# A change to a kernel

A Trainium2 kernel in Tile. Each change is traced through the code before it is run; then its result is given, and at the end why.

## The inputs

From the reference program:

~~~python
kernel_name = 'mk_conv_preact_d2_conv_nchw48_bc757a'
def setup_inputs(seed: int = 0):
    np.random.seed(seed)
    _w = jnp.asarray
    def _rec_inputs():
        import jax
        import jax.numpy as jnp
        _gk = jax.random.key(seed)
        x = -0.0004039 + 1 * jax.random.normal(jax.random.fold_in(_gk, 1), (32, 48, 64, 128), jnp.float32)
        return x
    x = _rec_inputs()
    def _L0_conv_setup():
        import jax, jax.numpy as jnp
        import numpy as np
        B, C, H, W = (32, 48, 64, 128)
        K = 5
        def _conv1d(x, w, b):
            y = jax.lax.conv_general_dilated(x, w, window_strides=(1,), padding=[(2, 2)], dimension_numbers=('NCH', 'OIH', 'NCH'))
            return y + b[None, :, None]
        key = jax.random.key(seed)
        ks = jax.random.split(key, 7)
        s = 0.02
        return {'x': jax.random.normal(ks[0], (B, C, H, W), dtype=jnp.float32), 'down_w': jax.random.normal(ks[1], (C, C, K), dtype=jnp.float32) * s, 'down_b': jax.random.normal(ks[2], (C,), dtype=jnp.float32) * s, 'right_w': jax.random.normal(ks[3], (C, C, K), dtype=jnp.float32) * s, 'right_b': jax.random.normal(ks[4], (C,), dtype=jnp.float32) * s, 'left_w': jax.random.normal(ks[5], (C, C, K), dtype=jnp.float32) * s, 'left_b': jax.random.normal(ks[6], (C,), dtype=jnp.float32) * s}
    _L0_conv_all = _L0_conv_setup()
    _L0_conv_in = {k: v for k, v in _L0_conv_all.items() if k in ('down_w', 'down_b', 'right_w', 'right_b', 'left_w', 'left_b', )}
    del _L0_conv_all
    def _L1_conv_setup():
        import jax, jax.numpy as jnp
        import numpy as np
        B, C, H, W = (32, 48, 64, 128)
        K = 5
        def _conv1d(x, w, b):
            y = jax.lax.conv_general_dilated(x, w, window_strides=(1,), padding=[(2, 2)], dimension_numbers=('NCH', 'OIH', 'NCH'))
            return y + b[None, :, None]
        key = jax.random.key(seed)
        ks = jax.random.split(key, 7)
        s = 0.02
        return {'x': jax.random.normal(ks[0], (B, C, H, W), dtype=jnp.float32), 'down_w': jax.random.normal(ks[1], (C, C, K), dtype=jnp.float32) * s, 'down_b': jax.random.normal(ks[2], (C,), dtype=jnp.float32) * s, 'right_w': jax.random.normal(ks[3], (C, C, K), dtype=jnp.float32) * s, 'right_b': jax.random.normal(ks[4], (C,), dtype=jnp.float32) * s, 'left_w': jax.random.normal(ks[5], (C, C, K), dtype=jnp.float32) * s, 'left_b': jax.random.normal(ks[6], (C,), dtype=jnp.float32) * s}
    _L1_conv_all = _L1_conv_setup()
    _L1_conv_in = {k: v for k, v in _L1_conv_all.items() if k in ('down_w', 'down_b', 'right_w', 'right_b', 'left_w', 'left_b', )}
    del _L1_conv_all
    return {
        "x": x,
        "L0_conv_down_w": _L0_conv_in["down_w"],
        "L0_conv_down_b": _L0_conv_in["down_b"],
        "L0_conv_right_w": _L0_conv_in["right_w"],
        "L0_conv_right_b": _L0_conv_in["right_b"],
        "L0_conv_left_w": _L0_conv_in["left_w"],
        "L0_conv_left_b": _L0_conv_in["left_b"],
        "L1_conv_down_w": _L1_conv_in["down_w"],
        "L1_conv_down_b": _L1_conv_in["down_b"],
        "L1_conv_right_w": _L1_conv_in["right_w"],
        "L1_conv_right_b": _L1_conv_in["right_b"],
        "L1_conv_left_w": _L1_conv_in["left_w"],
        "L1_conv_left_b": _L1_conv_in["left_b"],
    }
~~~

## The kernel

This version passes the check below. Parts that the changes do not touch are left out, as marked.

~~~python
from contextlib import ExitStack
import concourse.bass as bass
import concourse.tile as tile
from concourse import mybir
from concourse._compat import with_exitstack
F32 = mybir.dt.float32
AF = mybir.ActivationFunctionType
ALU = mybir.AluOpType
C = 48
ODD = 64
P = ODD + C
TAPS = 5
GROUPS = 16
GN_EPS = 1e-5
SIDES = (slice(0, C), slice(ODD, ODD + C))
GB = 8
E8 = 8
FULL = 128
NG = E8 * C // FULL
NQ = 4
LOAD = 16
DOWN, RIGHT, LEFT = range(3)
PIECES = (
# ... lines 24 to 34 left out
PRODUCTS = (
# ... lines 36 to 45 left out
PHASES = (
# ... lines 47 to 68 left out
):
    nc = tc.nc
    B, _, H, W = x.shape
    NK = W // E8
    NH = H // E8
    KQ = NK // NQ
    WQ = W // NQ
    N = NK * GB
    RUN = KQ * GB
    LINE = E8 * RUN
    UNIT = NH * LINE
    SLOT = 2 * NG * UNIT
    HALF = H // 2
    NGRP = B // GB
    BN = 512
    NBN = H * W // (2 * BN)
    CHANNEL = H * W * GB
    PAD = 1024
    assert N == FULL and SLOT == NG * HALF * N and SLOT == 6 * UNIT
    cpool = ctx.enter_context(tc.tile_pool(name="cpool", bufs=1))
    stat_pool = ctx.enter_context(tc.tile_pool(name="stat", bufs=1))
    dram = ctx.enter_context(tc.tile_pool(name="dram", bufs=1, space=bass.MemoryType.DRAM))
    ps_step = ctx.enter_context(
        tc.tile_pool(name="ps_step", bufs=1, space=bass.MemoryType.PSUM)
    )
    ps_stat = ctx.enter_context(
        tc.tile_pool(name="ps_stat", bufs=1, space=bass.MemoryType.PSUM)
    )
    def const(shape, name):
        return cpool.tile(shape, F32, tag=name, name=name)
    arena = const([FULL, 3 * SLOT + 4 * UNIT], "arena")
    slot = [arena[:, i * SLOT : (i + 1) * SLOT] for i in range(3)]
    stage = arena[:, 3 * SLOT :].rearrange("p (i n) -> p i n", i=4)
    wt = {k: const([FULL, NG, NG * FULL], f"w{k}") for k in ("down0", "down1", "right", "left")}
    bd = const([FULL, NG, 2, 3], "bd")
    mask_sb = const([P, P], "mask_sb")
    maskp = const([P, NG, FULL], "maskp")
    mask_in = const([FULL, NG, P], "mask_in")
    last = const([FULL, NG * N], "last")
    junk = const([FULL, BN], "junk")
    def kept(name):
        return [
            dram.tile([C, CHANNEL + PAD], F32, tag=f"{name}{g}", name=f"{name}{g}")[:, 0:CHANNEL]
            for g in range(NGRP)
        ]
    source = [kept("xin"), kept("mid")]
    ups = [kept("upa"), kept("upb")]
    taps = [
        [dram.tile([C, TAPS, C], F32, tag=f"taps{i}{j}", name=f"taps{i}{j}") for j in range(3)]
        for i in range(2)
    ]
    spill = [
        dram.tile([2 * NG, FULL, UNIT], F32, tag=f"spill{i}", name=f"spill{i}")
        for i in range(4)
    ]
    def wide_row(t, e, h0, h1):
        t = t.rearrange("c (i a e n) -> e a c i n", i=E8, a=NH, e=E8)[e, h0 // E8]
        return t[:, h0 % E8 : h0 % E8 + h1 - h0]
    def wide_col(t, e, j):
        t = t.rearrange("c (i m n) -> i c m n", i=E8, n=N)[e]
        return t[..., j * RUN : (j + 1) * RUN]
    def by_row(t, e, h0, h1):
        t = t.rearrange("c (i q a e n) -> e a c i q n", i=E8, q=NQ, a=NH, e=E8)[e, h0 // E8]
        return t[:, h0 % E8 : h0 % E8 + h1 - h0].rearrange("c i q n -> c (i q) n")
    def lines(t, h0, h1):
        t = t.rearrange("c (i q a n) -> a c i q n", i=E8, q=NQ, a=NH)[h0 // E8]
        return t[:, h0 % E8 : h0 % E8 + h1 - h0].rearrange("c i q n -> c (i q) n")
    def by_col(t, e, j):
        return t.rearrange("c (i q n) -> i q c n", i=E8, q=NQ)[e, j]
    def dma(dst, src, queue=None):
        (queue or nc.sync).dma_start(dst, src)
    tail = {}
    def in_order(fn, *args):
        traced = nc.cur_bb.bb.instructions
        n = len(traced)
        fn(*args)
        for ins in traced[n:]:
            if ins.engine in tail:
                tc.add_manual_dep(
                    ins,
                    tail[ins.engine].name,
                    mybir.DependencyInfo(
                        mybir.DependencyClass.NoSync, mybir.DependencyReason.DATA
                    ),
                    reason="in_order",
                )
            tail[ins.engine] = ins
    def pieces(o):
        return [(e, c0, c1, p0) for e, c0, c1, g, p0 in PIECES if g == o]
    coeffs = {}
    def slots(k):
        return (0, 1, 2) if k % 2 == 0 else (2, 1, 0)
    def load_weights(key: str, layer: int, way: int, queue, eng):
        t = taps[layer][way]
        for j in range(TAPS):
            d, si = divmod(TAPS - 1 - j, 2)
            dma(t[:, j], w[SIDES[si], layer, way, d, SIDES[0]], queue)
        eng.memset(wt[key], 0.0)
        for e, c0, c1, i, p0 in PIECES:
            to = C * (e - TAPS // 2) - FULL * (i - 1)
            dma(
                wt[key][p0 : p0 + c1 - c0, i, to : to + TAPS * C],
                t[c0:c1].rearrange("c k m -> c (k m)"),
                queue,
            )
    def load_constants(queue):
        for e, c0, c1, o, p0 in PIECES:
            dma(bd[p0 : p0 + c1 - c0, o], bias[c0:c1], queue)
            dma(mask_in[p0 : p0 + c1 - c0, o], mask[c0:c1], queue)
        dma(mask_sb, mask, queue)
        for e, c0, c1, o, p0 in PIECES:
            nc.gpsimd.tensor_copy(maskp[:, o, p0 : p0 + c1 - c0], mask_sb[:, c0:c1])
        nc.gpsimd.tensor_scalar(mask_in, mask_in, 2.0 / E8, None, ALU.mult)
    def stat_tile(shape, name, key):
        return stat_pool.tile(shape, F32, tag=name, name=f"{name}_{key}")
    def scaling(key, layer, g, averages, masks):
        n = len(masks)
        yield from averages(key)
        mean_p, var_p = averages.result
        def average(ps, rhs):
            for i in range(n):
                nc.tensor.matmul(ps, masks[i], rhs[:, i], start=i == 0, stop=i == n - 1)
        def expand(ps, rhs):
            for o in range(NG):
                nc.tensor.matmul(ps[:, o], maskp[:, o], rhs, start=True, stop=True)
        def small(name):
            return stat_tile([FULL, NG, GB], name, key)
        ps = ps_stat.tile([FULL, 2 * NG + 2, GB], F32, tag="ps_stat", name=f"ps_{key}")
        average(ps[0:P, 0], mean_p)
        yield
        mean_c = stat_tile([P, GB], "mean_c", key)
        nc.vector.tensor_copy(mean_c, ps[0:P, 0])
        yield
        expand(ps[:, 1 : 1 + NG], mean_c)
        yield
        mean = small("mean")
        nc.vector.tensor_copy(mean, ps[:, 1 : 1 + NG])
        at = mean if n > 1 else mean_c.unsqueeze(1)
        np_ = FULL if n > 1 else P
        dev = small("dev")[0:np_, 0:n]
        nc.vector.tensor_tensor(dev, mean_p, at, ALU.subtract)
        nc.vector.tensor_tensor(dev, dev, dev, ALU.mult)
        nc.vector.tensor_tensor(dev, dev, var_p, ALU.add)
        yield
        average(ps[0:P, 1 + NG], dev)
        yield
        var_c = stat_tile([P, GB], "var_c", key)
        nc.vector.tensor_copy(var_c, ps[0:P, 1 + NG])
        yield
        expand(ps[:, 2 + NG :], var_c)
        yield
        var = small("var")
        nc.vector.tensor_scalar(var, ps[:, 2 + NG :], GN_EPS, None, ALU.add)
        std = small("std")
        nc.scalar.activation(std, var, AF.Sqrt)
        yield
        yield
        r0 = small("r0")
        nc.vector.reciprocal(r0, std)
        t0 = small("t0")
        nc.vector.tensor_tensor(t0, var, r0, ALU.mult)
        nc.vector.tensor_tensor(t0, t0, r0, ALU.mult)
        yield
        nc.vector.tensor_scalar(t0, t0, -0.5, 1.5, ALU.mult, ALU.add)
        scale, offset = (
            stat_pool.tile(
                [FULL, NG, GB], F32, tag=f"{t}{layer}{g}", name=f"{t}{layer}{g}"
            )
            for t in ("scale", "offset")
        )
        nc.vector.tensor_tensor(scale, r0, t0, ALU.mult)
        nc.vector.scalar_tensor_tensor(offset, mean, -1.0, scale, ALU.mult, ALU.mult)
        coeffs[layer, g] = scale, offset
    class InputStats:
        def __init__(self, key, nv):
            self.nv = nv
            self.st = stat_tile([P, GB, NBN * 6], "bn", key)
            if nv < GB:
                self.sum, self.neg, self.dev2 = (
                    stat_tile([P, GB - nv, NBN], f"{n}_x", key) for n in ("sum", "neg", "dev2")
                )
        def take(self, i, nat, b):
            for n in range(nat.shape[-1] // BN):
                at = slice(6 * (i + n), 6 * (i + n + 1))
                nc.vector.bn_stats(self.st[:, b, at], nat[:, b, n * BN : (n + 1) * BN])
        def take_others(self, i, nat):
            k = nat.shape[-1] // BN
            for square in (False, True):
                for b in range(self.nv, GB):
                    for n in range(k):
# ... lines 259 to 305 left out
        def __init__(self, key):
            self.st = stat_tile([FULL, NG * GB, NQ * 6], "bn", key)
        def take(self, j, g, nat, b):
            view = nat.rearrange("p (n b) -> p b n", b=GB)
            nc.vector.bn_stats(self.st[:, g * GB + b, 6 * j : 6 * (j + 1)], view[:, b])
        def __call__(self, key):
            mv = stat_tile([FULL, NG, GB, 2], "mv_r", key)
            for g in range(NG):
                for b in range(GB):
                    nc.vector.bn_aggr(mv[:, g, b], self.st[:, g * GB + b])
                yield
            self.result = mv[:, :, :, 0], mv[:, :, :, 1]
    class ResultStatsA:
        def __init__(self, key):
            self.sum, self.neg, self.dev2 = (
                stat_tile([FULL, NG * GB, NQ], n, key) for n in ("sum", "neg", "dev2")
            )
        def take(self, j, g, nat):
            n = UNIT // GB
            view = nat.rearrange("p (n b) -> p b n", b=GB)
            at = slice(g * GB, (g + 1) * GB)
            for b in range(GB):
                i = g * GB + b
                nc.scalar.activation(
                    junk[:, 0:n], view[:, b], AF.Identity, accum_out=self.sum[:, i, j : j + 1]
                )
            nc.scalar.mul(self.neg[:, at, j], self.sum[:, at, j], -1.0 / n)
            for b in range(GB):
                i = g * GB + b
                nc.scalar.activation(
                    junk[:, 0:n],
                    view[:, b],
                    AF.Square,
                    bias=self.neg[:, i, j : j + 1],
                    accum_out=self.dev2[:, i, j : j + 1],
                )
# ... lines 342 to 361 left out
    x_masks = [mask_sb]
    r_masks = [mask_in[:, g] for g in range(NG)]
    def take_in(g, h0, nat):
        n = nat.shape[-1] // W
        for s in range(2):
            h = h0 + s * n
            if n < E8:
                dma(
                    nat[SIDES[s]],
                    x[g * GB : (g + 1) * GB, :, h : h + n].rearrange("b c h w -> c b (h w)"),
                )
            else:
                for b in range(GB):
                    take_batch(g, b, h, s, nat)
    def take_batch(g, b, h, s, nat):
        n = nat.shape[-1] // W
        dma(nat[SIDES[s], b], x[g * GB + b, :, h : h + n].rearrange("c h w -> c (h w)"))
    def permute(nat, r0, perm, engines):
        rows = perm.shape[-1] // (W * GB)
        src = nat.rearrange("p b (r q k e) -> p r q e k b", q=NQ, k=KQ, e=E8)
        dst = perm.rearrange("p (r q e k b) -> p r q e k b", r=rows, q=NQ, e=E8, b=GB)
        for i in range(rows * NQ):
            r, q = divmod(i, NQ)
            nc.gpsimd.tensor_copy(dst[:, r, q], src[:, r0 + r, q])
    def put_out(g, h, perm, stride):
        n = perm.shape[-1] // (W * GB)
        for s in range(2):
            dma(
                lines(source[0][g], h + s * stride, h + s * stride + n),
                perm[SIDES[s]].rearrange("p (m n) -> p m n", n=LINE),
            )
    def permute_wide(nat, r, perm, engines):
        src = nat.rearrange("p b (r k e) -> p r e k b", k=NK, e=E8)
        dst = perm.rearrange("p (e k b) -> p e k b", e=E8, b=GB)
        for i in range(NQ):
            eng = engines[i * len(engines) // NQ]
            copy = eng.copy if eng is nc.scalar else eng.tensor_copy
            e = slice(i * E8 // NQ, (i + 1) * E8 // NQ)
            copy(dst[:, e], src[:, r, e])
    def put_out_wide(g, h, perm, stride):
        for s in range(2):
            a, i = divmod(h + s * stride, E8)
            n = (i * NH + a) * W * GB
            dma(source[0][g][:, n : n + W * GB], perm[SIDES[s]])
    def row_views(k):
        return [slot[i].rearrange("p (o h n) -> p o h n", o=NG, h=HALF) for i in slots(k)]
    def row(k, h):
        return row_views(k)[h // HALF][:, :, h % HALF]
    def move_rows(k, h0, h1, to_dram, both=False):
        _, layer, g = PHASES[k]
        view = row_views(k)[h0 // HALF]
        t = (ups if to_dram else source)[layer][g]
        wide = not to_dram and (layer, g) == (0, 0)
        queues = [nc.sync, nc.scalar] if both else [nc.sync]
        for h in range(h0, h1, E8):
            end = min(h1, h + E8)
            for o in range(NG):
                for i, (e, c0, c1, p0) in enumerate(pieces(o)):
                    here = view[p0 : p0 + c1 - c0, o, h % HALF : h % HALF + end - h]
                    if wide:
                        dma(here, wide_row(t, e, h, end)[c0:c1])
                        continue
                    here = here.rearrange("p h (q n) -> p (h q) n", q=NQ)
                    there = by_row(t, e, h, end)[c0:c1]
                    if to_dram:
                        dma(there, here, queues[i % len(queues)])
                    else:
                        dma(here, there)
    def scale_rows(k, h0, h1):
        _, layer, g = PHASES[k]
        scale, offset = coeffs[layer, g]
        view = row_views(k)[h0 // HALF][:, :, h0 % HALF : h0 % HALF + h1 - h0]
        view = view.rearrange("p o h (k b) -> p o b h k", b=GB)
        for b in range(GB):
            for o in range(NG):
                args = view[:, o, b], scale[:, o, b : b + 1], offset[:, o, b : b + 1]
                if k == h0 == 0 and o:
                    nc.vector.tensor_scalar(args[0], *args, ALU.mult, ALU.add)
                else:
                    nc.scalar.activation(
                        args[0], args[0], AF.Identity, bias=args[2], scale=args[1]
                    )
    UNITS = [(g, half) for g in range(NG) for half in range(2)]
    def quarter(k, j):
        return slot[slots(k)[j % 3]].rearrange("p (o s n) -> p s o n", s=2, o=NG)
    def load_unit(k, j, i, a0=0, a1=NH, both=False):
        _, layer, pair = PHASES[k]
        o, half = UNITS[i]
        part = slice(a0 * LINE, a1 * LINE)
        queues = [nc.sync, nc.scalar] if both else [nc.sync]
        for n, (e, c0, c1, p0) in enumerate(pieces(o)):
            dma(
                quarter(k, j)[p0 : p0 + c1 - c0, half, o, part],
                by_col(ups[layer][2 * pair + half], e, j)[c0:c1, part],
                queues[n % len(queues)],
            )
    def spill_unit(k, i, back):
        _, layer, pair = PHASES[k]
        o, half = UNITS[i]
        here, there = quarter(k, 0)[:, half, o], spill[2 * layer + pair][i]
        if back:
            dma(here, there)
        else:
            dma(there, here)
    HH = NH // 2
    def load_residual(k, j, i, nat):
        _, layer, pair = PHASES[k]
# ... lines 469 to 480 left out
        view = nat.rearrange("p (s n) -> p s n", s=2)
        part = slice(r * HH * LINE, (r + 1) * HH * LINE)
        for e, c0, c1, p0 in pieces(o):
# ... lines 484 to 488 left out
    def add_residual(k, j, i, nat):
        o, half = UNITS[i]
        unit = quarter(k, j)[:, half, o]
        nc.gpsimd.tensor_tensor(unit, unit, nat, ALU.add)
    def keep_result(k, j, i):
        _, layer, pair = PHASES[k]
        o, half = UNITS[i]
        for e, c0, c1, p0 in pieces(o):
            dma(
                by_col(source[1][2 * pair + half], e, j)[c0:c1],
                quarter(k, j)[p0 : p0 + c1 - c0, half, o],
            )
    def add_permuted(k, j, i, nat, perm, engines):
        o, r = divmod(i, 2)
        res = quarter(k, j)[:, :, o].rearrange(
            "p s (a e k b) -> p a s b k e", a=NH, e=E8, b=GB
        )[:, r * HH : (r + 1) * HH]
        inp = nat.rearrange("p (s a e k b) -> p a s b k e", s=2, a=HH, e=E8, b=GB)
        dst = perm.rearrange("p (a s b k e) -> p a s b k e", a=HH, s=2, b=GB, e=E8)
        for a in range(HH):
            for s in range(2):
                engines[(2 * a + s) % len(engines)].tensor_tensor(
                    dst[:, a, s], res[:, a, s], inp[:, a, s], ALU.add
                )
    def store_result(k, j, i, perm, both=False):
        pair = PHASES[k][2]
        o, r = divmod(i, 2)
        both = out[2 * pair * GB : 2 * (pair + 1) * GB]
        dst = both.rearrange("b c (a e) w -> e a c b w", e=E8)[..., j * WQ : (j + 1) * WQ]
        src = perm.rearrange("p (a b n) -> p a b n", a=HH, b=2 * GB)
        queues = [nc.sync, nc.scalar] if both else [nc.sync]
        for a in range(HH):
            for e, c0, c1, p0 in pieces(o):
                to = queues[a % len(queues)]
                dma(dst[e, r * HH + a, c0:c1], src[p0 : p0 + c1 - c0, a], to)
    def step(key, weights, b_at, src, inp, dst, whole, part):
        ps = [
            ps_step.tile([FULL, N], F32, tag=f"step{o}", name=f"step{o}_{key}")
            for o in range(NG)
        ]
        left = [sum(1 for p in PRODUCTS if p[1] == o) for o in range(NG)]
        seen = [0] * NG
        for i, o, s in PRODUCTS:
            seen[o] += 1
            nc.tensor.matmul(
                part(whole(ps[o]), -s),
                weights[:, i, FULL * (o - NG * s - i + 1) : FULL * (o - NG * s - i + 2)],
                part(src(i), s),
                start=seen[o] == 1,
                stop=seen[o] == left[o],
            )
            if seen[o] == left[o]:
                layer, way = b_at
                nc.vector.scalar_tensor_tensor(
                    dst(o),
                    whole(ps[o]),
                    bd[:, o, layer, way : way + 1],
                    inp(o),
                    ALU.add,
                    ALU.add,
                )
    def row_step(k, h, prev, inp, name):
        _, layer, g = PHASES[k]
        def part(t, s):
            return t[:, max(0, s) * GB : N + min(0, s) * GB]
# ... lines 554 to 562 left out
        )
    def col_step(k, way, v0, v1):
        _, layer, pair = PHASES[k]
        def col(v):
            kb, e = divmod(v, E8)
            j, kk = divmod(kb, KQ)
            view = slot[slots(k)[j % 3]].rearrange(
                "p (o m e k b) -> p o e k m b", o=NG, e=E8, k=KQ, b=GB
            )
            return lambda o: view[:, o, e, kk]
        def part(t, s):
            t = t.rearrange("p (s a) b -> p s a b", s=2)
            return t[:, :, max(0, s) : NH + min(0, s)] if s else t
# ... lines 576 to 599 left out
    agenda = []
    def at(t, fn, *args):
        agenda.append((t, len(agenda), fn, args))
    def spread(t, gen, every):
        def go(t):
            if next(gen, "end") != "end":
                at(t + every, go, t + every)
                agenda.sort(key=lambda a: a[:2])
        at(t, go, t)
    def plan_input(g, t0, every, work, lag, nats, perms):
        stats = InputStats(f"x{g}", GB // 2)
        rows = nats[0].shape[-1] // W
        ahead, pieces_of = len(nats), rows * W // BN
        per = rows * W * GB // perms[0].shape[-1]
        for j in range(H // (2 * rows)):
            t = t0 + every * j
            nat = nats[j % ahead]
            if j == 0:
                for i in range(ahead):
                    at(t - 16 + 8 * i, take_in, g, 2 * rows * i, nats[i])
            for i in range(per):
                perm, r = perms[i % len(perms)], i * rows // per
                at(t + i * work / per, permute, nat, r, perm, None)
                at(t + i * work / per + 4, put_out, g, 2 * rows * j + r, perm, rows)
            for b in range(stats.nv):
                at(t + lag + 1.25 * b, stats.take, pieces_of * j, nat, b)
            at(t + lag, stats.take_others, pieces_of * j, nat)
            if j + ahead < H // (2 * rows):
                free = t + max(work, lag + 1.25 * stats.nv)
                at(free, take_in, g, 2 * rows * (j + ahead), nat)
        spread(t + work + lag, scaling(f"x{g}", 0, g, stats, x_masks), 1)
    def plan_rows(k, t0, prev):
        follow = PHASES[k + 1][0] == "cols" and follows(k + 1)
        for h0 in range(0, H, LOAD):
            if k == 0:
                break
            first = {"cols": -28, "rows": -44}[prev]
            t = t0 + h0 + (first if k > 1 else -34 if h0 < HALF else -30)
            at(t, move_rows, k, h0, h0 + LOAD, False)
            at(t + 15, scale_rows, k, h0, h0 + LOAD)
        cuts = list(range(0, H + 1, E8))
        if follow:
            cuts = [0, 1, 4] + cuts[1:]
        for h0, h1 in zip(cuts, cuts[1:]):
            t = t0 + 2 * (H - 1) - h0 + (24 if k == 0 else 0)
            at(t, move_rows, k, h0, h1, True, follow and h0 == 0)
        at(
            t0 + H - 1,
            nc.gpsimd.tensor_copy,
            last.rearrange("p (o n) -> p o n", o=NG),
            row(k, H - 1),
        )
    def follows(k):
        _, layer, pair = PHASES[k]
        return PHASES[k - 1] == ("rows", layer, 2 * pair + 1)
    def plan_cols(k, t0, prev):
        _, layer, pair = PHASES[k]
        n = 2 * NG
        after = prev == "cols"
        for i in range(n):
            if follows(k) and UNITS[i][1] == 1:
                at(t0 - 13 + i, load_unit, k, 0, i, 2, NH)
                at(t0 - 6 + i / n, load_unit, k, 0, i, 1, 2)
                at(t0, load_unit, k, 0, i, 0, 1, True)
                at(t0 + 1.5, load_unit, k, 1, i)
            else:
                at(t0 - (30 if after else 70) + 2 * i, load_unit, k, 0, i)
                at(t0 - (-3 if after else 24) + 2 * i, load_unit, k, 1, i)
            at(t0 + (38 if after else 8) + 2 * i, load_unit, k, 2, i)
            at(t0 + 33 + 2 * i, spill_unit, k, i, False)
            at(t0 + 50 + 2 * i, load_unit, k, 3, i)
        final = k == len(PHASES) - 1
        left = t0 + W - 1
        end = left + W - 1
        for i in range(n):
            at(left + 64 + 2 * i, spill_unit, k, i, True)
# ... lines 676 to 681 left out
        stats = None
        if layer == 0:
            stats = ResultStatsV(f"r{2 * pair}"), ResultStatsA(f"r{2 * pair + 1}")
        tiles = [stage[:, i] for i in range(4)]
        nats, perms = (tiles, None) if layer == 0 else (tiles[0:2], tiles[2:4])
        ahead = len(nats)
# ... lines 688 to 715 left out
    def last_tiles(k):
        s = slot[slots(k)[2]].rearrange("p (i n) -> p i n", i=2 * NG)
        return [s[:, i] for i in range(2 * NG)]
    def last_loads(k):
        for i, nat in enumerate(last_tiles(k)):
            load_residual(k, 0, i, nat)
    def last_results(k):
        for i, nat in enumerate(last_tiles(k)):
            perm = stage[:, i % 4]
            add_permuted(k, 0, i, nat, perm, [nc.vector, nc.gpsimd, nc.vector])
            store_result(k, 0, i, perm, True)
    starts = [0]
    for kind, *_ in PHASES:
        starts.append(starts[-1] + 2 * ((H if kind == "rows" else W) - 1))
    for k, (kind, layer, _) in enumerate(PHASES):
        (plan_rows if kind == "rows" else plan_cols)(k, starts[k], PHASES[k - 1][0])
    def wide_nat(i0, n):
        return arena[0:P, i0 : i0 + GB * n * W].rearrange("p (b m) -> p b m", b=GB)
    tiles = [stage[0:P, i] for i in range(4)]
    nats = [wide_nat(2 * SLOT + i * UNIT * 4, 8) for i in range(2)]
    plan_input(1, starts[0] + 36, 11, 11, 4, nats, tiles[2:4])
    nats = [wide_nat(3 * SLOT, 4)]
    plan_input(2, starts[2] + 9, 14.5, 6, 5, nats, tiles[2:4])
    plan_input(3, starts[3] + 60, 15, 6, 5, nats, tiles[2:4])
    def more_weights(key, layer, way):
        load_weights(key, layer, way, nc.sync, nc.gpsimd)
    at(starts[1] + 20, more_weights, "right", 0, RIGHT)
    at(starts[1] + 24, more_weights, "left", 0, LEFT)
    at(starts[3] + 10, more_weights, "down1", 1, DOWN)
    at(starts[8] - W + 11, more_weights, "right", 1, RIGHT)
    at(starts[8] + 10, more_weights, "left", 1, LEFT)
    def first_group():
        load_weights("down0", 0, DOWN, nc.scalar, nc.gpsimd)
        rows = HALF // 2
        parts = [wide_nat(SLOT + i * 2 * HALF * N * 2, rows) for i in range(2)]
        for i in range(2):
            for b in range(GB):
                (nc.vector if b % 2 else nc.gpsimd).memset(parts[i][32:64, b], 0.0)
        load_constants(nc.scalar)
        def take(i, b):
            for s in range(2):
                take_batch(0, b, i * HALF + s * rows, s, parts[i])
        stats = InputStats("x0", GB)
        spare = [wt[key].rearrange("p i n -> p (i n)") for key in ("down1", "right", "left")]
        perms = [t[0:P, 0 : W * GB] for t in spare]
        perms += [row_views(0)[0][0:P, o, 24:32].rearrange("p h n -> p (h n)") for o in range(NG)]
        def permute_rows(i, r0, r1):
            for r in range(r0, r1):
                ring = perms if i == 0 else perms[0:3]
                engines = [nc.gpsimd, nc.scalar] if i == 0 else [nc.gpsimd]
                permute_wide(parts[i], r, ring[r % len(ring)], engines)
        def put_rows(i, r0, r1):
            for r in range(r0, r1):
                ring = perms if i == 0 else perms[0:3]
                put_out_wide(0, i * HALF + r, ring[r % len(ring)], rows)
        for b in range(GB):
            take(0, b)
        for b in range(4):
            take(1, b)
        for b in range(GB):
            stats.take(0, parts[0], b)
        permute_rows(0, 0, 6)
        put_rows(0, 0, 6)
        for b in range(4, GB):
            take(1, b)
        for b in range(GB):
            stats.take(NBN // 2, parts[1], b)
        permute_rows(0, 6, 8)
        put_rows(0, 6, 8)
        move_rows(0, 0, 8, False)
        for r in range(8, 16, 4):
            permute_rows(0, r, r + 4)
            put_rows(0, r, r + 4)
        move_rows(0, 8, 16, False)
        for _ in scaling("x0", 0, 0, stats, x_masks):
            pass
        scale_rows(0, 0, 8)
        move_rows(0, 16, 32, False)
        scale_rows(0, 8, 16)
        for r in range(16):
            permute_rows(1, r, r + 1)
            put_rows(1, r, r + 1)
        scale_rows(0, 16, 32)
        move_rows(0, 32, 48, False)
    in_order(first_group)
    at(starts[0] + 23, move_rows, 0, 48, 64, False)
    at(starts[0] + 14, scale_rows, 0, 32, 48)
    at(starts[0] + 32, scale_rows, 0, 48, 64)
    agenda.sort(key=lambda a: a[:2])
    done = 0
    def catch_up(t):
        while agenda and agenda[0][0] <= t:
            _, _, fn, args = agenda.pop(0)
            in_order(fn, *args)
    for k in range(len(PHASES)):
        for one in scans(k):
            catch_up(done)
            in_order(one)
            done += 1
    catch_up(float("inf"))
_WAYS = ("down", "right", "left")
# ... lines 817 to 819 left out
    for layer in range(2):
        for way, name in enumerate(_WAYS):
# ... lines 822 to 831 left out
def _group_mask(np):
    group = np.full(P, -1)
    for s in SIDES:
        group[s] = np.arange(C) // (C // GROUPS)
    same = (group[:, None] == group[None, :]) & (group[:, None] >= 0)
    return np.where(same, np.float32(GROUPS / (2 * C)), np.float32(0))
def kernel(**inputs):
# ... lines 839 to 845 left out
    args = [
        nc.dram_tensor(name, a.shape, mybir.dt.from_np(a.dtype), kind="ExternalInput").ap()
        for name, a in arrays.items()
    ]
    args.append(nc.dram_tensor("out_0", x.shape, F32, kind="ExternalOutput").ap())
# ... lines 851 to 855 left out
~~~

## The check

Each version is built for the chip and then run in the instruction-level simulator with its race detector on. The run must end, and the outputs must be finite and agree with the reference within bounds. A version can fail by a data race, a semaphore race, a deadlock, NaN or inf, wrong values, a read of memory that it has not written, or a refusal by the build. The simulator fills memory that was never written with NaN and refuses most reads of bytes that still belong to an earlier tile. Tile gives a tile its slot at its first write; tiles of one tag take their slots in the order in which the code first writes them, while other ready work may be reordered; a deadlock over slots is found when the kernel is built. The race detector takes semaphore waits and drains, with what follows from them, as order. Queue order serves between TensorE's matmuls and transposes, except in the row-tile case below; on another engine it does not order a compute instruction's write after an earlier compute instruction's read, whatever the distance. It also counts as data races, when nothing orders them, two engines on one PSUM bank and 32-partition quadrant, reads included; two matmuls from different row tiles of one tiling mode into one bank and quadrant; and two Pool instructions in which different Q7 cores both read or both write the same 16 partitions, the cores being counted from each operand's start partition. A wait on an engine's compute instruction covers its earlier compute instructions. Most reads of SBUF or PSUM bytes last written under another tensor's name are refused, padding included.

## Change 1, to the kernel above

~~~diff
--- before.py
+++ after.py
@@ -91,6 +91,9 @@
     ps_step = ctx.enter_context(
         tc.tile_pool(name="ps_step", bufs=1, space=bass.MemoryType.PSUM)
     )
+    ps_rows = ctx.enter_context(
+        tc.tile_pool(name="ps_rows", bufs=1, space=bass.MemoryType.PSUM)
+    )
     ps_stat = ctx.enter_context(
         tc.tile_pool(name="ps_stat", bufs=1, space=bass.MemoryType.PSUM)
     )
@@ -135,8 +138,8 @@
         return t[:, h0 % E8 : h0 % E8 + h1 - h0].rearrange("c i q n -> c (i q) n")
     def by_col(t, e, j):
         return t.rearrange("c (i q n) -> i q c n", i=E8, q=NQ)[e, j]
-    def dma(dst, src, queue=None):
-        (queue or nc.sync).dma_start(dst, src)
+    def dma(dst, src):
+        nc.sync.dma_start(dst, src)
     tail = {}
     def in_order(fn, *args):
         traced = nc.cur_bb.bb.instructions
@@ -158,24 +161,24 @@
     coeffs = {}
     def slots(k):
         return (0, 1, 2) if k % 2 == 0 else (2, 1, 0)
-    def load_weights(key: str, layer: int, way: int, queue, eng):
+    def load_weights(key: str, layer: int, way: int, dma=dma):
         t = taps[layer][way]
         for j in range(TAPS):
             d, si = divmod(TAPS - 1 - j, 2)
-            dma(t[:, j], w[SIDES[si], layer, way, d, SIDES[0]], queue)
-        eng.memset(wt[key], 0.0)
+            dma(t[:, j], w[SIDES[si], layer, way, d, SIDES[0]])
+        nc.gpsimd.memset(wt[key], 0.0)
         for e, c0, c1, i, p0 in PIECES:
             to = C * (e - TAPS // 2) - FULL * (i - 1)
             dma(
                 wt[key][p0 : p0 + c1 - c0, i, to : to + TAPS * C],
                 t[c0:c1].rearrange("c k m -> c (k m)"),
-                queue,
             )
-    def load_constants(queue):
+    def load_constants(dma):
+        dma(mask_sb, mask)
         for e, c0, c1, o, p0 in PIECES:
-            dma(bd[p0 : p0 + c1 - c0, o], bias[c0:c1], queue)
-            dma(mask_in[p0 : p0 + c1 - c0, o], mask[c0:c1], queue)
-        dma(mask_sb, mask, queue)
+            dma(bd[p0 : p0 + c1 - c0, o], bias[c0:c1])
+            dma(mask_in[p0 : p0 + c1 - c0, o], mask[c0:c1])
+    def spread_masks():
         for e, c0, c1, o, p0 in PIECES:
             nc.gpsimd.tensor_copy(maskp[:, o, p0 : p0 + c1 - c0], mask_sb[:, c0:c1])
         nc.gpsimd.tensor_scalar(mask_in, mask_in, 2.0 / E8, None, ALU.mult)
@@ -205,7 +208,8 @@
         nc.vector.tensor_copy(mean, ps[:, 1 : 1 + NG])
         at = mean if n > 1 else mean_c.unsqueeze(1)
         np_ = FULL if n > 1 else P
-        dev = small("dev")[0:np_, 0:n]
+        spare = small("dev")
+        dev = spare[0:np_, 0:n]
         nc.vector.tensor_tensor(dev, mean_p, at, ALU.subtract)
         nc.vector.tensor_tensor(dev, dev, dev, ALU.mult)
         nc.vector.tensor_tensor(dev, dev, var_p, ALU.add)
@@ -223,9 +227,9 @@
         nc.scalar.activation(std, var, AF.Sqrt)
         yield
         yield
-        r0 = small("r0")
+        r0 = std
         nc.vector.reciprocal(r0, std)
-        t0 = small("t0")
+        t0 = spare
         nc.vector.tensor_tensor(t0, var, r0, ALU.mult)
         nc.vector.tensor_tensor(t0, t0, r0, ALU.mult)
         yield
@@ -242,7 +246,7 @@
     class InputStats:
         def __init__(self, key, nv):
             self.nv = nv
-            self.st = stat_tile([P, GB, NBN * 6], "bn", key)
+            self.st = stat_tile([P, nv, NBN * 6], "bn" if nv == GB else "bn_x", key)
             if nv < GB:
                 self.sum, self.neg, self.dev2 = (
                     stat_tile([P, GB - nv, NBN], f"{n}_x", key) for n in ("sum", "neg", "dev2")
@@ -407,16 +411,15 @@
         return [slot[i].rearrange("p (o h n) -> p o h n", o=NG, h=HALF) for i in slots(k)]
     def row(k, h):
         return row_views(k)[h // HALF][:, :, h % HALF]
-    def move_rows(k, h0, h1, to_dram, both=False):
+    def move_rows(k, h0, h1, to_dram):
         _, layer, g = PHASES[k]
         view = row_views(k)[h0 // HALF]
         t = (ups if to_dram else source)[layer][g]
         wide = not to_dram and (layer, g) == (0, 0)
-        queues = [nc.sync, nc.scalar] if both else [nc.sync]
         for h in range(h0, h1, E8):
             end = min(h1, h + E8)
             for o in range(NG):
-                for i, (e, c0, c1, p0) in enumerate(pieces(o)):
+                for e, c0, c1, p0 in pieces(o):
                     here = view[p0 : p0 + c1 - c0, o, h % HALF : h % HALF + end - h]
                     if wide:
                         dma(here, wide_row(t, e, h, end)[c0:c1])
@@ -424,7 +427,7 @@
                     here = here.rearrange("p h (q n) -> p (h q) n", q=NQ)
                     there = by_row(t, e, h, end)[c0:c1]
                     if to_dram:
-                        dma(there, here, queues[i % len(queues)])
+                        dma(there, here)
                     else:
                         dma(here, there)
     def scale_rows(k, h0, h1):
@@ -435,25 +438,27 @@
         for b in range(GB):
             for o in range(NG):
                 args = view[:, o, b], scale[:, o, b : b + 1], offset[:, o, b : b + 1]
-                if k == h0 == 0 and o:
-                    nc.vector.tensor_scalar(args[0], *args, ALU.mult, ALU.add)
-                else:
-                    nc.scalar.activation(
-                        args[0], args[0], AF.Identity, bias=args[2], scale=args[1]
-                    )
+                nc.scalar.activation(
+                    args[0], args[0], AF.Identity, bias=args[2], scale=args[1]
+                )
+    def scale_at_once(k, h0, h1, eng):
+        _, layer, g = PHASES[k]
+        view = row_views(k)[h0 // HALF][:, :, h0 % HALF : h0 % HALF + h1 - h0]
+        view = view.rearrange("p o h (k b) -> p o (h k) b", b=GB)
+        for t, op in zip(coeffs[layer, g], (ALU.mult, ALU.add)):
+            t = t.unsqueeze(2).to_broadcast([FULL, NG, (h1 - h0) * NK, GB])
+            eng.tensor_tensor(view, view, t, op)
     UNITS = [(g, half) for g in range(NG) for half in range(2)]
     def quarter(k, j):
         return slot[slots(k)[j % 3]].rearrange("p (o s n) -> p s o n", s=2, o=NG)
-    def load_unit(k, j, i, a0=0, a1=NH, both=False):
+    def load_unit(k, j, i, a0=0, a1=NH):
         _, layer, pair = PHASES[k]
         o, half = UNITS[i]
         part = slice(a0 * LINE, a1 * LINE)
-        queues = [nc.sync, nc.scalar] if both else [nc.sync]
-        for n, (e, c0, c1, p0) in enumerate(pieces(o)):
+        for e, c0, c1, p0 in pieces(o):
             dma(
                 quarter(k, j)[p0 : p0 + c1 - c0, half, o, part],
                 by_col(ups[layer][2 * pair + half], e, j)[c0:c1, part],
-                queues[n % len(queues)],
             )
     def spill_unit(k, i, back):
         _, layer, pair = PHASES[k]
@@ -510,17 +515,15 @@
                 engines[(2 * a + s) % len(engines)].tensor_tensor(
                     dst[:, a, s], res[:, a, s], inp[:, a, s], ALU.add
                 )
-    def store_result(k, j, i, perm, both=False):
+    def store_result(k, j, i, perm):
         pair = PHASES[k][2]
         o, r = divmod(i, 2)
         both = out[2 * pair * GB : 2 * (pair + 1) * GB]
         dst = both.rearrange("b c (a e) w -> e a c b w", e=E8)[..., j * WQ : (j + 1) * WQ]
         src = perm.rearrange("p (a b n) -> p a b n", a=HH, b=2 * GB)
-        queues = [nc.sync, nc.scalar] if both else [nc.sync]
         for a in range(HH):
             for e, c0, c1, p0 in pieces(o):
-                to = queues[a % len(queues)]
-                dma(dst[e, r * HH + a, c0:c1], src[p0 : p0 + c1 - c0, a], to)
+                dma(dst[e, r * HH + a, c0:c1], src[p0 : p0 + c1 - c0, a])
     def step(key, weights, b_at, src, inp, dst, whole, part):
         ps = [
             ps_step.tile([FULL, N], F32, tag=f"step{o}", name=f"step{o}_{key}")
@@ -606,17 +609,15 @@
                 at(t + every, go, t + every)
                 agenda.sort(key=lambda a: a[:2])
         at(t, go, t)
-    def plan_input(g, t0, every, work, lag, nats, perms):
+    def plan_input(g, times, work, lag, nats, perms):
         stats = InputStats(f"x{g}", GB // 2)
         rows = nats[0].shape[-1] // W
         ahead, pieces_of = len(nats), rows * W // BN
         per = rows * W * GB // perms[0].shape[-1]
-        for j in range(H // (2 * rows)):
-            t = t0 + every * j
+        for j, t in enumerate(times):
             nat = nats[j % ahead]
-            if j == 0:
-                for i in range(ahead):
-                    at(t - 16 + 8 * i, take_in, g, 2 * rows * i, nats[i])
+            if j == 0 and g > 1:
+                at(t - 7, take_in, g, 0, nat)
             for i in range(per):
                 perm, r = perms[i % len(perms)], i * rows // per
                 at(t + i * work / per, permute, nat, r, perm, None)
@@ -624,25 +625,32 @@
             for b in range(stats.nv):
                 at(t + lag + 1.25 * b, stats.take, pieces_of * j, nat, b)
             at(t + lag, stats.take_others, pieces_of * j, nat)
-            if j + ahead < H // (2 * rows):
+            if j + ahead < len(times):
                 free = t + max(work, lag + 1.25 * stats.nv)
                 at(free, take_in, g, 2 * rows * (j + ahead), nat)
         spread(t + work + lag, scaling(f"x{g}", 0, g, stats, x_masks), 1)
     def plan_rows(k, t0, prev):
-        follow = PHASES[k + 1][0] == "cols" and follows(k + 1)
-        for h0 in range(0, H, LOAD):
-            if k == 0:
-                break
-            first = {"cols": -28, "rows": -44}[prev]
-            t = t0 + h0 + (first if k > 1 else -34 if h0 < HALF else -30)
-            at(t, move_rows, k, h0, h0 + LOAD, False)
-            at(t + 15, scale_rows, k, h0, h0 + LOAD)
+        if k == 1:
+            ahead, scaled = (-34, -18, 2, 18), (-14, -2, 17, 33)
+        elif prev == "cols":
+            ahead, scaled = (-28, -12, 4, 20), (-13, 3, 19, 35)
+        else:
+            ahead, scaled = (-54, -43, 0, 11), (-22, -8, 16, 30)
+        if k:
+            for i in range(4):
+                at(t0 + ahead[i], move_rows, k, i * LOAD, (i + 1) * LOAD, False)
+                at(t0 + scaled[i], scale_rows, k, i * LOAD, (i + 1) * LOAD)
         cuts = list(range(0, H + 1, E8))
-        if follow:
+        following = PHASES[k + 1][0] == "cols"
+        if following and follows(k + 1):
             cuts = [0, 1, 4] + cuts[1:]
         for h0, h1 in zip(cuts, cuts[1:]):
-            t = t0 + 2 * (H - 1) - h0 + (24 if k == 0 else 0)
-            at(t, move_rows, k, h0, h1, True, follow and h0 == 0)
+            t = t0 + 2 * (H - 1) - h0
+            if k == 0:
+                t += 24
+            elif not following:
+                t = t0 + 92 + 5 * (H - h1) / E8 + (34 if h1 <= HALF else 0)
+            at(t, move_rows, k, h0, h1, True)
         at(
             t0 + H - 1,
             nc.gpsimd.tensor_copy,
@@ -660,7 +668,7 @@
             if follows(k) and UNITS[i][1] == 1:
                 at(t0 - 13 + i, load_unit, k, 0, i, 2, NH)
                 at(t0 - 6 + i / n, load_unit, k, 0, i, 1, 2)
-                at(t0, load_unit, k, 0, i, 0, 1, True)
+                at(t0, load_unit, k, 0, i, 0, 1)
                 at(t0 + 1.5, load_unit, k, 1, i)
             else:
                 at(t0 - (30 if after else 70) + 2 * i, load_unit, k, 0, i)
@@ -723,7 +731,7 @@
         for i, nat in enumerate(last_tiles(k)):
             perm = stage[:, i % 4]
             add_permuted(k, 0, i, nat, perm, [nc.vector, nc.gpsimd, nc.vector])
-            store_result(k, 0, i, perm, True)
+            store_result(k, 0, i, perm)
     starts = [0]
     for kind, *_ in PHASES:
         starts.append(starts[-1] + 2 * ((H if kind == "rows" else W) - 1))
@@ -732,75 +740,124 @@
     def wide_nat(i0, n):
         return arena[0:P, i0 : i0 + GB * n * W].rearrange("p (b m) -> p b m", b=GB)
     tiles = [stage[0:P, i] for i in range(4)]
-    nats = [wide_nat(2 * SLOT + i * UNIT * 4, 8) for i in range(2)]
-    plan_input(1, starts[0] + 36, 11, 11, 4, nats, tiles[2:4])
+    nats1 = [wide_nat(2 * SLOT + i * UNIT * 4, 8) for i in range(2)]
+    plan_input(1, [starts[0] + 38 + 13 * j for j in range(4)], 11, 5, nats1, tiles[2:4])
     nats = [wide_nat(3 * SLOT, 4)]
-    plan_input(2, starts[2] + 9, 14.5, 6, 5, nats, tiles[2:4])
-    plan_input(3, starts[3] + 60, 15, 6, 5, nats, tiles[2:4])
+    times = [starts[2] + 9 + 14.5 * j for j in range(8)]
+    plan_input(2, times, 6, 5, nats, tiles[2:4])
+    times = [t + 15 * j for t in (starts[3] + 42, starts[4] + 24) for j in range(4)]
+    plan_input(3, times, 6, 7, nats, tiles[2:4])
     def more_weights(key, layer, way):
-        load_weights(key, layer, way, nc.sync, nc.gpsimd)
+        load_weights(key, layer, way)
     at(starts[1] + 20, more_weights, "right", 0, RIGHT)
     at(starts[1] + 24, more_weights, "left", 0, LEFT)
     at(starts[3] + 10, more_weights, "down1", 1, DOWN)
     at(starts[8] - W + 11, more_weights, "right", 1, RIGHT)
     at(starts[8] + 10, more_weights, "left", 1, LEFT)
     def first_group():
-        load_weights("down0", 0, DOWN, nc.scalar, nc.gpsimd)
+        later = []
+        def hold(dst, src):
+            later.append((dst, src))
+        def let_go(n):
+            for _ in range(min(n, len(later))):
+                dma(*later.pop(0))
+        spare = {k: wt[k].rearrange("p i n -> p (i n)") for k in ("down1", "right", "left")}
+        to_row = [spare["right"][0:C, i * FULL : (i + 1) * FULL] for i in range(9)]
+        to_row += [spare["left"][0:C, 0:FULL]]
+        one = last[0:C, 0 : C + 1]
+        nc.vector.memset(one, 0.0)
+        nc.vector.memset(spare["right"], 0.0)
+        nc.vector.memset(spare["left"], 0.0)
+        ident = dram.tile([C, C + 1], F32, tag="ident", name="ident")
+        dma(ident, one)
+        nc.vector.memset(one[:, 0:1], 1.0)
+        dma(ident[:, 0:1], one[:, 0:1])
+        square = ident.rearrange("c n -> (c n)")[0 : C * C].rearrange("(c n) -> c n", n=C)
+        for m, (e, c0, c1, o, p0) in zip(to_row, PIECES):
+            hold(m[c0:c1, p0 : p0 + c1 - c0], square[c0:c1, c0:c1])
         rows = HALF // 2
         parts = [wide_nat(SLOT + i * 2 * HALF * N * 2, rows) for i in range(2)]
         for i in range(2):
             for b in range(GB):
                 (nc.vector if b % 2 else nc.gpsimd).memset(parts[i][32:64, b], 0.0)
-        load_constants(nc.scalar)
+        load_weights("down0", 0, DOWN, hold)
+        load_constants(hold)
         def take(i, b):
             for s in range(2):
                 take_batch(0, b, i * HALF + s * rows, s, parts[i])
         stats = InputStats("x0", GB)
-        spare = [wt[key].rearrange("p i n -> p (i n)") for key in ("down1", "right", "left")]
-        perms = [t[0:P, 0 : W * GB] for t in spare]
+        perms = [spare["down1"][0:P, 0 : W * GB]]
         perms += [row_views(0)[0][0:P, o, 24:32].rearrange("p h n -> p (h n)") for o in range(NG)]
+        more = [spare[k][0:P, 0 : W * GB] for k in ("down1", "right", "left")]
         def permute_rows(i, r0, r1):
             for r in range(r0, r1):
-                ring = perms if i == 0 else perms[0:3]
-                engines = [nc.gpsimd, nc.scalar] if i == 0 else [nc.gpsimd]
+                ring = more if i else perms
+                engines = [nc.gpsimd] if i else [nc.gpsimd, nc.scalar] if r < 8 else [nc.scalar]
                 permute_wide(parts[i], r, ring[r % len(ring)], engines)
         def put_rows(i, r0, r1):
             for r in range(r0, r1):
-                ring = perms if i == 0 else perms[0:3]
+                ring = more if i else perms
                 put_out_wide(0, i * HALF + r, ring[r % len(ring)], rows)
+        def rows_by_product(h0, n):
+            src = parts[0][0:C].rearrange("p b (r k e) -> p e r k b", k=NK, e=E8)
+            for o in range(NG):
+                ps = ps_rows.tile([FULL, n * N], F32, tag=f"rows{o}", name=f"rows{o}_{h0}")
+                mine = [(e, m) for m, (e, _, _, g, _) in zip(to_row, PIECES) if g == o]
+                for i, (e, m) in enumerate(mine):
+                    nc.tensor.matmul(
+                        ps.rearrange("p (r k b) -> p r k b", r=n, b=GB),
+                        m,
+                        src[:, e, h0 : h0 + n],
+                        start=i == 0,
+                        stop=i == len(mine) - 1,
+                    )
+                nc.scalar.copy(
+                    row_views(0)[0][:, o, h0 : h0 + n],
+                    ps.rearrange("p (r n) -> p r n", n=N),
+                )
         for b in range(GB):
             take(0, b)
+            let_go(4 if b > 1 else 0)
         for b in range(4):
             take(1, b)
+            let_go(5)
         for b in range(GB):
             stats.take(0, parts[0], b)
-        permute_rows(0, 0, 6)
-        put_rows(0, 0, 6)
+        for r in range(4):
+            permute_rows(0, r, r + 1)
+            rows_by_product(4 * r, 4)
+        put_rows(0, 0, 4)
         for b in range(4, GB):
             take(1, b)
+            let_go(5)
+        spread_masks()
         for b in range(GB):
             stats.take(NBN // 2, parts[1], b)
-        permute_rows(0, 6, 8)
-        put_rows(0, 6, 8)
-        move_rows(0, 0, 8, False)
-        for r in range(8, 16, 4):
+        permute_rows(0, 4, 8)
+        put_rows(0, 4, 8)
+        move_rows(0, 16, 24, False)
+        for _ in scaling("x0", 0, 0, stats, x_masks):
+            pass
+        scale_at_once(0, 0, 4, nc.vector)
+        scale_at_once(0, 4, 8, nc.gpsimd)
+        scale_rows(0, 8, 16)
+        for r in (8, 12):
             permute_rows(0, r, r + 4)
             put_rows(0, r, r + 4)
-        move_rows(0, 8, 16, False)
-        for _ in scaling("x0", 0, 0, stats, x_masks):
-            pass
-        scale_rows(0, 0, 8)
-        move_rows(0, 16, 32, False)
-        scale_rows(0, 8, 16)
+        move_rows(0, 24, 32, False)
+        scale_rows(0, 16, 24)
         for r in range(16):
             permute_rows(1, r, r + 1)
             put_rows(1, r, r + 1)
-        scale_rows(0, 16, 32)
+        scale_rows(0, 24, 32)
         move_rows(0, 32, 48, False)
+        scale_rows(0, 32, 40)
+        take_in(1, 0, nats1[0])
     in_order(first_group)
-    at(starts[0] + 23, move_rows, 0, 48, 64, False)
-    at(starts[0] + 14, scale_rows, 0, 32, 48)
-    at(starts[0] + 32, scale_rows, 0, 48, 64)
+    at(starts[0] + 10, scale_rows, 0, 40, 48)
+    at(starts[0] + 20, move_rows, 0, 48, 64, False)
+    at(starts[0] + 22, take_in, 1, 16, nats1[1])
+    at(starts[0] + 34, scale_rows, 0, 48, 64)
     agenda.sort(key=lambda a: a[:2])
     done = 0
     def catch_up(t):
~~~

### Trace

Step 1. The diff in order.
- New pool `ps_rows`, tags `rows0..2`, bufs=1.
- `dma` loses its queue. `load_weights` and `load_constants` take a DMA function, and `spread_masks` is split out.
- `scaling`: `r0` becomes `std`, and `t0` becomes the `dev` tile.
- `InputStats.st` becomes `[P, nv, 48]`, tag `bn_x` when nv=4.
- `move_rows`, `load_unit` and `store_result` lose `both`. `scale_rows` is ScalarE only, and `scale_at_once` is new.
- `plan_input` takes `times`; `plan_rows` gets new load, scale and store times.
- `first_group`: identity in DRAM, held DMAs, rows 0..15 by matmul, a ring of four scratch rows, an early `take_in` for group 1.

Step 2. PSUM. NG=3, N=128. `ps_rows.tile([FULL, n * N]...)` with n=4 is 512 fp32, 2048 bytes, exactly one bank. Banks: 3 (step) + 3 (rows) + 1 (stat) = 7 of 8. The Trainium skill's PSUM page limits one matmul output to one bank of 512 fp32; this meets it.

Step 3. Does SBUF still fit? SLOT=12288 and UNIT=2048, so the arena is 45056 x 4 = 180224 bytes. Weights are 4 x 4608 = 18432. The small constants are 72 (96 if padded to 32) + 448 + 1536 + 1344 + 1536 + 2048. The pool is 205664. Statistics: `bn` 2304 (the result form is larger), `bn_x` 768, three `_x` tiles 384, `sum/neg/dev2` 1152, `mv_r` 192, 16 coefficient tiles 1536, mean, dev, var and std 384, and two `_c` tiles 64: 6784. The sum is 212448 against about 212,800, so about 400 bytes remain for tiles in the hidden `__call__`. A `[P, GB, 2]` aggregate would be 64 bytes. The lines are left out, so the total is not fully formed; nothing printed exceeds it.

Step 4. Identity. `one` is `last[0:48, 0:49]`, zeroed, sent to `ident`, then column 0 is set to 1 and sent again. Flat positions r*49 hold ones. Viewed as 48 x 48, r*49 = r*48 + r, so the diagonal is one, up to 47*49 = 2303. Both writes cover the `ident` tile before `square` is read, and Tile orders write, overwrite and read of that tile. `last` is fully written later by its `tensor_copy`, before the row scan's use.

Step 5. Are all held DMAs released before their readers? Eight blocks of 48 channels cut at 128 and 256 give 10 pieces. Held: 10 + (5+10) + (1+20) = 46. `let_go(4 if b > 1 else 0)` releases 24, the next four `let_go(5)` release 20 (44), and the first trip of the third loop releases the last 2. The 10 `to_row` copies are first out, well before the products. Tap writes precede tap reads in the list. `spread_masks()` stands after the third loop, and `memset(wt[key])` is traced before any held copy into it. That closes.

Step 6. Product. For e, `m` is `[48,128]`, `src[:, e, h0:h0+4]` is `[48,4,16,8]`, and the output view is `[128,4,16,8]`. SBUF operands start at partition 0. The zero memsets of `right` and `left` precede the identity blocks, so unlisted entries are zero. Each output partition gets one channel, once: group 0 takes e=0, e=1 and channels 0..31 of e=2, filling 48+48+32 = 128. `parts[0]` side 0 holds rows 0..15, so h0 = 0, 4, 8, 12 write rows 0..15 of slot 0 in (k b) order, the layout that `wide_row` would load. `start=i == 0` opens each group in its own bank.

Step 7. Can `rows0_4` deadlock on its single slot? Its first matmul waits for the earlier `nc.scalar.copy`, which is traced earlier. ScalarE's chain before it holds only permutes and earlier copies. Trace order is itself a valid order, so no cycle forms.

Step 8. Scratch ring: `down1` and rows 24..31 of each o in slot 0, four buffers of 1024 elements. Rows 0..3 are permuted, then put; 4..7 likewise, then 8..11 and 12..15. Product rows stop at 15 and `move_rows(0, 16, 24)` stops below 24. `move_rows(0, 24, 32)` follows every put from the ring. Rows 16..23 need r=0..7, put before that move. For part 1 the ring becomes `more`, after the last product has read `right` and `left`.

Step 9. `scale_at_once(0, 0, 4, nc.vector)`: the view is `[128,3,64,8]`, with h stride 128 = 16*8, so (h k) merges. The coefficient `[128,3,8]` unsqueezes at 2 and broadcasts to that shape. SBUF operands are legal on VectorE and GpSimd. `scaling("x0")` is exhausted before it. Every row of 0..63 is scaled once: 0-4, 4-8, 8-16, 16-24, 24-32, 32-40, 40-48 (t=10), 48-64 (t=34, loaded at 20). Each comes before the scan reaches it.

Step 10. Do the reused statistics tiles collide between keys? `dev` now lives until `scale`, and `std` too. A following key writes `mean` before either, and `mean` was already held until `offset`, which ends the earlier key. The longer lives add no cycle. `average(ps[0:P, 1 + NG], dev)` is read before `t0` overwrites the tile, and Tile tracks that. `t0` is written over all 128 partitions before it is read. `take` touches only b < nv.

Step 11. Group 1 input. `nats1` covers 24576..40960; slot 1 ends at 24576. `take_in(1, 0, nats1[0])` follows all of part 1's permutes. Pad partitions 48..63 there keep the zeros of the parts' memsets. Trips start at 38, 51, 64, 77. Last put: 77+8.25+4 = 89.25, before `move_rows(1, 0, 16)` at 92. Coefficients: scaling starts at 93 and has 10 printed yields, against a use at 112, leaving room for 8 yields in the hidden `__call__`.

Step 12. Group 3 is read at `starts[3]+35` instead of +44, and its permutes into `stage` start at +42 instead of +60. Whether an earlier column phase still needs `stage` then lies in left-out `plan_cols` lines. Within the group, each nat is last used at +10.75, refilled at +12 and used again at +15 at the earliest.

Step 13. Row stores when rows follow. Rows 56..63 are final by t0+70 and stored at +92; rows 32..39 are final at +94, stored at +107; rows 0..7 final at +126, stored at +161. The next phase loads the shared middle slot at its 0, which is t0+126, after +107. The first slot is next loaded no earlier than a column load at t0+182. For phase 1, phase 0 stores row 32's block at 118, and the middle slot loads at 128.

Step 14. Weighing. No printed line yields a fault. The remaining doubts are the about 400 bytes, the hidden yields and the hidden use of `stage`; none can be counted as a finding. The riskiest new access is the matmul read of `to_row`, closed by the `spare` memsets and the `let_go` counts. The forecast is that the version will pass.

Verdict before the run: it passes the check (chance of passing: 80 in 100).

### Result

The version passed the check. It also gave the right result on a Trainium2 chip.

## Why change 1 passed

A near version deadlocked:

~~~text
DeadlockException: Deadlock detected!
Tile bn_x3_125 (needed by I-11038, InstBNStats from kernel.py::256) is waiting for a slot of tag 'bn' of pool 'stat' (bufs=1); all of that tag's slots are held by bn_r0_109.
If the tiles on a line above must be live at the same time, raise bufs= for their tag or give some of them another tag.
  line 907, in kernel: with tile.TileContext(nc) as tc:
~~~

From that version to this one:

~~~diff
--- before.py
+++ after.py
@@ -209,5 +209,6 @@
         at = mean if n > 1 else mean_c.unsqueeze(1)
         np_ = FULL if n > 1 else P
-        dev = small("dev")[0:np_, 0:n]
+        spare = small("dev")
+        dev = spare[0:np_, 0:n]
         nc.vector.tensor_tensor(dev, mean_p, at, ALU.subtract)
         nc.vector.tensor_tensor(dev, dev, dev, ALU.mult)
@@ -227,7 +228,7 @@
         yield
         yield
-        r0 = small("r0")
+        r0 = std
         nc.vector.reciprocal(r0, std)
-        t0 = small("t0")
+        t0 = spare
         nc.vector.tensor_tensor(t0, var, r0, ALU.mult)
         nc.vector.tensor_tensor(t0, t0, r0, ALU.mult)
@@ -246,5 +247,5 @@
         def __init__(self, key, nv):
             self.nv = nv
-            self.st = stat_tile([P, GB, NBN * 6], "bn", key)
+            self.st = stat_tile([P, nv, NBN * 6], "bn" if nv == GB else "bn_x", key)
             if nv < GB:
                 self.sum, self.neg, self.dev2 = (
~~~

A new order on one shared slot was the easiest thing to break. `stat` has `bufs=1`, and `ResultStatsV` keeps `st` under tag `"bn"` until its last `bn_aggr`. The change makes group 3's times `starts[3] + 42` with lag 7, so its first `stats.take` falls at +49. In the first kernel, +60 with lag 5 put it at +65, and the one tag sufficed.

The near version had the new times and one tag. Its message names `bn_x3` waiting for tag `bn`, held by `bn_r0`. `in_order` chains every traced instruction behind the previous one on its engine. The first `InstBNStats` of x3 therefore stands on VectorE ahead of later `bn_stats` or `bn_aggr` calls on r0's tile, likely the ones that must run before the slot is released. The hidden `plan_cols` lines hold the exact times.

`"bn" if nv == GB else "bn_x"` gives x1, x2 and x3 a slot of their own. Only x0, r0 and r2 then share `bn`, and x0 is finished inside `first_group`. That the tag has one slot, which `bn_r0` held, comes from the message; that a slot is free again only after its tile's last accessor is Tile's release rule. Reusing `std` and `dev` saves two 96-byte tiles; whether the build needs that was not run.

The trace in hindsight. Recounted: 7 banks, 212448 bytes, 46 held DMAs, group 1 puts ending at 89.25 and scaling from 93 all hold. The forecast came without the central risk. Step 1 lists the tag `bn_x`, and step 3 counts its 768 bytes, but no step asks which tile would hold `bn` when x3 first writes. Step 10 tests slot order for `dev` and `std` only, and step 12 sees group 3 move earlier but looks only at `stage`. Step 14 ranks `to_row` as riskiest. The pass settles the about 400 bytes, the hidden yields and `stage`. Steps 3, 11 and 12 rested on left-out lines, and said so; the ten pieces of step 5 come from the left-out `PIECES`.

To carry over. When a change moves work earlier in a kernel whose engine order is fixed by manual dependencies, list for every single-slot tag which tile holds it at the new time, and whether that tile's last access is traced before the newcomer's first write.
